# Pairwise products over four batch tiles: reloads of `x_in` moved to the Activation queue, counted on one semaphore per load, and first and last trips peeled with a credit semaphore for `proj`

A Trainium2 kernel in raw Bass, reviewed for correctness before it was run.

## The reference

~~~python
import numpy as np
import jax
import jax.numpy as jnp
def _softmax(x, axis=-1):
    return jax.nn.softmax(x, axis=axis)
def _gelu(x):
    return jax.nn.gelu(x, approximate=True)
def _silu(x):
    return jax.nn.silu(x)
def _sigmoid(x):
    return jax.nn.sigmoid(x)
def _layernorm(x, axis=-1, eps=1e-05):
    m = jnp.mean(x, axis=axis, keepdims=True)
    v = jnp.var(x, axis=axis, keepdims=True)
    return (x - m) / jnp.sqrt(v + eps)
def _scatter_add(tgt, idx, src, axis=0):
    return tgt.at[idx].add(src)
def _segment_sum(src, seg, n):
    return jax.ops.segment_sum(src, seg, n)
kernel_name = 'mk_rec_standalone_d1_rec_r8_252215'
def setup_inputs(seed: int=0):
    np.random.seed(seed)
    _w = jnp.asarray
    def _rec_inputs():
        import jax
        import jax.numpy as jnp
        _rk = jax.random.key(seed)
        r_x = -0.000123307 + 1.00004 * jax.random.normal(jax.random.fold_in(_rk, 1), (512, 40, 128), jnp.float32)
        return r_x
    r_x = _rec_inputs()
    def _L0_rec_setup():
        import jax, jax.numpy as jnp
        import numpy as np
        NUM_FEAT = 40
        EMBED_DIM = 128
        BATCH = 256
        _I, _J = np.triu_indices(NUM_FEAT, k=1)
        PAIR_I = jnp.asarray(_I, dtype=jnp.int32)
        PAIR_J = jnp.asarray(_J, dtype=jnp.int32)
        key = jax.random.key(seed)
        k1, k2 = jax.random.split(key)
        x = jax.random.normal(k1, (BATCH, NUM_FEAT, EMBED_DIM), dtype=jnp.float32)
        W = jax.random.normal(k2, (EMBED_DIM, EMBED_DIM), dtype=jnp.float32) * (1.0 / np.sqrt(EMBED_DIM))
        return {'x': x, 'W': W}
    _L0_rec_all = _L0_rec_setup()
    _L0_rec_in = {k: v for k, v in _L0_rec_all.items() if k in ('W',)}
    del _L0_rec_all
    return {'r_x': r_x, 'L0_rec_W': _L0_rec_in['W']}
def reference(r_x, L0_rec_W):
    import jax
    import jax.numpy as jnp
    def _L0_rec_ref(x, W):
        import jax, jax.numpy as jnp
        import numpy as np
        NUM_FEAT = 40
        EMBED_DIM = 128
        BATCH = 256
        _I, _J = np.triu_indices(NUM_FEAT, k=1)
        PAIR_I = jnp.asarray(_I, dtype=jnp.int32)
        PAIR_J = jnp.asarray(_J, dtype=jnp.int32)
        proj = jnp.einsum('bnd,ed->bne', x, W)
        out = proj[:, PAIR_I, :] * proj[:, PAIR_J, :]
        return out
    y = _L0_rec_ref(r_x, L0_rec_W)
    return y
_drawn_inputs = setup_inputs
def setup_inputs(seed=0):
    import zlib
    import numpy as np
    out = dict(_drawn_inputs(seed))
    spreads = {}
    factors = {}
    for name, (base, spread) in spreads.items():
        noise = np.random.default_rng([zlib.crc32(name.encode()), seed]).standard_normal(out[name].shape)
        drawn = base * np.exp(spread * noise) if base else spread * noise
        out[name] = jnp.asarray(drawn.astype(out[name].dtype))
    for name, factor in factors.items():
        out[name] = (out[name] * factor).astype(out[name].dtype)
    return out
~~~

## The kernel before

This version passed the check below.

~~~python
import numpy as np
import concourse.bass as bass
from concourse import mybir
from contextlib import ExitStack
P = 128
FEATURES = 40
DIM = 128
PAIRS = FEATURES * (FEATURES - 1) // 2
FIRST_PAIR = [i * (FEATURES - 1) - i * (i - 1) // 2 for i in range(FEATURES)]
LOAD_FEATURES = 8
LOADS = FEATURES // LOAD_FEATURES
GROUP = 4
GROUPS = FEATURES // GROUP
GROUPS_PER_LOAD = LOAD_FEATURES // GROUP
CHUNK = 39
CHUNKS = PAIRS // CHUNK
SLOTS = 5
ROUNDS = CHUNKS // SLOTS
assert LOADS * LOAD_FEATURES == FEATURES and GROUPS * GROUP == FEATURES
assert CHUNKS * CHUNK == PAIRS and ROUNDS * SLOTS == CHUNKS and GROUPS % 2 == 0
def load_range(load):
    return FEATURES - (load + 1) * LOAD_FEATURES, FEATURES - load * LOAD_FEATURES
def group_range(group):
    return FEATURES - (group + 1) * GROUP, FEATURES - group * GROUP
def chunk_range(chunk):
    return PAIRS - (chunk + 1) * CHUNK, PAIRS - chunk * CHUNK
def chunk_rows(chunk):
    low, high = chunk_range(chunk)
    rows = []
    for i in reversed(range(FEATURES - 1)):
        a, b = max(low, FIRST_PAIR[i]), min(high, FIRST_PAIR[i + 1])
        if a < b:
            rows.append((i, i + 1 + a - FIRST_PAIR[i], b - a, a - low))
    return rows
def pairwise_products(nc, x, w, out):
    fp32 = mybir.dt.float32
    ALU = mybir.AluOpType
    tiles = x.shape[0] // P
    assert x.shape[0] == tiles * P
    with ExitStack() as ctx:
        def sbuf(name, shape):
            return ctx.enter_context(nc.sbuf_tensor(name, shape, fp32))
        def psum(name, shape):
            return ctx.enter_context(nc.psum_tensor(name, shape, fp32))
        def sem(name):
            return ctx.enter_context(nc.semaphore(name))
        x_in = sbuf("x_in", [P, FEATURES, DIM])
        proj = sbuf("proj", [P, 2, FEATURES, DIM])
        products = [sbuf(f"products{s}", [P, CHUNK, DIM]) for s in range(SLOTS)]
        x_turned = [sbuf(f"x_turned{k}", [DIM, GROUP, P]) for k in range(2)]
        w_in = sbuf("w_in", [DIM, DIM])
        w_turned = sbuf("w_turned", [DIM, DIM])
        identity = sbuf("identity", [P, P])
        turned_ps = [psum(f"turned_ps{k}", [DIM, GROUP, P]) for k in range(2)]
        proj_ps = [psum(f"proj_ps{k}", [P, GROUP, DIM]) for k in range(2)]
        w_ps = psum("w_ps", [DIM, DIM])
        w_loaded = sem("w_loaded")
        x_loaded = [sem(f"x_loaded{k}") for k in range(LOADS)]
        x_reloaded = [sem(f"x_reloaded{k}") for k in range(LOADS)]
        identity_zeroed = sem("identity_zeroed")
        identity_made = sem("identity_made")
        w_in_ps = sem("w_in_ps")
        w_ready = sem("w_ready")
        group_turned = sem("group_turned")
        x_turned_ready = sem("x_turned_ready")
        group_projected = sem("group_projected")
        proj_ready = sem("proj_ready")
        chunk_ready = sem("chunk_ready")
        tile_multiplied = sem("tile_multiplied")
        stored = [sem(f"stored{s}") for s in range(SLOTS)]
        block = ctx.enter_context(nc.Block())
        @block.sync
        def _(sp):
            for load in range(LOADS):
                a, b = load_range(load)
                sp.dma_start(x_in[:, a:b, :], x[0:P, a:b, :]).then_inc(x_loaded[load], 16)
            with sp.Fori(0, tiles) as tile:
                for chunk in range(CHUNKS):
                    a, b = chunk_range(chunk)
                    sp.wait_ge(chunk_ready, tile * CHUNKS + (chunk + 1))
                    sp.nop(nofuse=True)
                    sp.dma_start(out[bass.ds(tile * P, P), a:b, :],
                                 products[chunk % SLOTS][:, :, :]).then_inc(stored[chunk % SLOTS], 16)
            for slot in range(SLOTS):
                sp.wait_ge(stored[slot], 16 * tiles * ROUNDS)
        @block.gpsimd
        def _(pool):
            pool.memset(identity[:, :], 0.0).then_inc(identity_zeroed, 1)
            pool.wait_ge(identity_zeroed, 1)
            pool.affine_select(out=identity[:, :], in_=identity[:, :], compare_op=ALU.not_equal, fill=1.0,
                               base=0, pattern=[[-1, P]], channel_multiplier=1).then_inc(identity_made, 1)
            with pool.Fori(1, tiles) as tile:
                for load in range(LOADS):
                    a, b = load_range(load)
                    pool.wait_ge(group_turned, tile * GROUPS + ((load + 1) * GROUPS_PER_LOAD - GROUPS))
                    pool.dma_start(x_in[:, a:b, :], x[bass.ds(tile * P, P), a:b, :]).then_inc(x_reloaded[load], 16)
        @block.tensor
        def _(pe):
            pe.wait_ge(identity_made, 1)
            pe.wait_ge(w_loaded, 16)
            pe.transpose(w_ps[:, :], w_in[:, :], identity[:, :]).then_inc(w_in_ps, 1)
            pe.wait_ge(w_ready, 1)
            with pe.Fori(0, tiles) as tile:
                def turn(group):
                    if group % GROUPS_PER_LOAD == 0:
                        pe.wait_ge(x_loaded[group // GROUPS_PER_LOAD], 16)
                        pe.wait_ge(x_reloaded[group // GROUPS_PER_LOAD], 16 * tile)
                    a, b = group_range(group)
                    for n in range(a, b):
                        last = pe.transpose(turned_ps[group % 2][:, n - a, :], x_in[:, n, :], identity[:, :])
                    last.then_inc(group_turned, 1)
                def project(group):
                    pe.wait_ge(x_turned_ready, tile * GROUPS + (group + 1))
                    if group >= 2:
                        pe.wait_ge(proj_ready, tile * GROUPS + (group - 1))
                    for k in range(GROUP):
                        last = pe.matmul(proj_ps[group % 2][:, k, :], x_turned[group % 2][:, k, :], w_turned[:, :],
                                         start=True, stop=True)
                    last.then_inc(group_projected, 1)
                turn(0)
                for group in range(1, GROUPS):
                    turn(group)
                    project(group - 1)
                project(GROUPS - 1)
                pe.wait_ge(proj_ready, tile * GROUPS + GROUPS)
        @block.scalar
        def _(act):
            act.dma_start(w_in[:, :], w).then_inc(w_loaded, 16)
            act.wait_ge(w_in_ps, 1)
            act.copy(w_turned[:, :], w_ps[:, :]).then_inc(w_ready, 1)
            with act.Fori(0, tiles) as tile:
                def carry_turned(group):
                    act.wait_ge(group_turned, tile * GROUPS + (group + 1))
                    act.copy(x_turned[group % 2][:, :, :], turned_ps[group % 2][:, :, :]).then_inc(x_turned_ready, 1)
                def carry_projected(group):
                    a, b = group_range(group)
                    act.wait_ge(group_projected, tile * GROUPS + (group + 1))
                    act.copy(proj[:, tile % 2, a:b, :], proj_ps[group % 2][:, :, :]).then_inc(proj_ready, 1)
                carry_turned(0)
                for group in range(1, GROUPS):
                    carry_turned(group)
                    carry_projected(group - 1)
                carry_projected(GROUPS - 1)
                act.wait_ge(tile_multiplied, tile)
        @block.vector
        def _(dve):
            with dve.Fori(0, tiles) as tile:
                groups_here = 0
                for chunk in range(CHUNKS):
                    dve.wait_ge(stored[chunk % SLOTS], 16 * ROUNDS * tile + 16 * (chunk // SLOTS))
                    rows = chunk_rows(chunk)
                    for i, j, count, place in rows:
                        group = (FEATURES - 1 - i) // GROUP
                        if group >= groups_here:
                            groups_here = group + 1
                            dve.wait_ge(proj_ready, tile * GROUPS + groups_here)
                        last = dve.tensor_tensor(
                            products[chunk % SLOTS][:, place:place + count, :],
                            proj[:, tile % 2, i:i + 1, :].broadcast_to([P, count, DIM]),
                            proj[:, tile % 2, j:j + count, :], ALU.mult)
                    last.then_inc(chunk_ready, 1)
                dve.wait_ge(chunk_ready, tile * CHUNKS + CHUNKS)
                dve.sem_inc(tile_multiplied, 1)
_INS = ["r_x", "L0_rec_W"]
def kernel(**inputs):
    import concourse.bacc as _bacc
    from concourse.bass_utils import run_bass_kernel_spmd as _run
    nc = _bacc.Bacc("TRN2", target_bir_lowering=False, num_devices=1)
    arrays, args = {}, []
    for name in _INS:
        a = np.ascontiguousarray(inputs[name])
        arrays[f"in_{name}_dram"] = a
        args.append(nc.dram_tensor(f"in_{name}_dram", a.shape, mybir.dt.from_np(a.dtype), kind="ExternalInput").ap())
    shape = (inputs["r_x"].shape[0], PAIRS, DIM)
    args.append(nc.dram_tensor("out_dram", shape, mybir.dt.float32, kind="ExternalOutput").ap())
    pairwise_products(nc, *args)
    r = _run(nc, [arrays], core_ids=[0])
    return r.results[0]["out_dram"]
~~~

## The change

The kernel projects 40 features per sample through W and multiplies every feature pair, streaming 128-sample tiles across the engines. This version issues the next tile's loads from the Scalar engine as soon as it has seen the matching transposes finish, so the Pool loop goes away and `x_loaded` counts first loads and reloads alike. `proj_free` starts with two credits, one per half of `proj`, and the Vector engine returns one after each tile. The Scalar engine's last tile and the Vector engine's first tile are peeled, so that neither needless loads nor needless waits are emitted.

~~~diff
--- before.py
+++ after.py
@@ -31,8 +31,12 @@
         a, b = max(low, FIRST_PAIR[i]), min(high, FIRST_PAIR[i + 1])
         if a < b:
             rows.append((i, i + 1 + a - FIRST_PAIR[i], b - a, a - low))
     return rows
+def group_of(i):
+    return (FEATURES - 1 - i) // GROUP
+def groups_for(chunk):
+    return group_of(chunk_rows(chunk)[-1][0]) + 1 if chunk >= 0 else 0
 def pairwise_products(nc, x, w, out):
     fp32 = mybir.dt.float32
     ALU = mybir.AluOpType
     tiles = x.shape[0] // P
@@ -55,9 +59,8 @@
         proj_ps = [psum(f"proj_ps{k}", [P, GROUP, DIM]) for k in range(2)]
         w_ps = psum("w_ps", [DIM, DIM])
         w_loaded = sem("w_loaded")
         x_loaded = [sem(f"x_loaded{k}") for k in range(LOADS)]
-        x_reloaded = [sem(f"x_reloaded{k}") for k in range(LOADS)]
         identity_zeroed = sem("identity_zeroed")
         identity_made = sem("identity_made")
         w_in_ps = sem("w_in_ps")
         w_ready = sem("w_ready")
@@ -65,9 +68,9 @@
         x_turned_ready = sem("x_turned_ready")
         group_projected = sem("group_projected")
         proj_ready = sem("proj_ready")
         chunk_ready = sem("chunk_ready")
-        tile_multiplied = sem("tile_multiplied")
+        proj_free = sem("proj_free")
         stored = [sem(f"stored{s}") for s in range(SLOTS)]
         block = ctx.enter_context(nc.Block())
         @block.sync
         def _(sp):
@@ -88,13 +91,8 @@
             pool.memset(identity[:, :], 0.0).then_inc(identity_zeroed, 1)
             pool.wait_ge(identity_zeroed, 1)
             pool.affine_select(out=identity[:, :], in_=identity[:, :], compare_op=ALU.not_equal, fill=1.0,
                                base=0, pattern=[[-1, P]], channel_multiplier=1).then_inc(identity_made, 1)
-            with pool.Fori(1, tiles) as tile:
-                for load in range(LOADS):
-                    a, b = load_range(load)
-                    pool.wait_ge(group_turned, tile * GROUPS + ((load + 1) * GROUPS_PER_LOAD - GROUPS))
-                    pool.dma_start(x_in[:, a:b, :], x[bass.ds(tile * P, P), a:b, :]).then_inc(x_reloaded[load], 16)
         @block.tensor
         def _(pe):
             pe.wait_ge(identity_made, 1)
             pe.wait_ge(w_loaded, 16)
@@ -102,10 +100,9 @@
             pe.wait_ge(w_ready, 1)
             with pe.Fori(0, tiles) as tile:
                 def turn(group):
                     if group % GROUPS_PER_LOAD == 0:
-                        pe.wait_ge(x_loaded[group // GROUPS_PER_LOAD], 16)
-                        pe.wait_ge(x_reloaded[group // GROUPS_PER_LOAD], 16 * tile)
+                        pe.wait_ge(x_loaded[group // GROUPS_PER_LOAD], 16 * tile + 16)
                     a, b = group_range(group)
                     for n in range(a, b):
                         last = pe.transpose(turned_ps[group % 2][:, n - a, :], x_in[:, n, :], identity[:, :])
                     last.then_inc(group_turned, 1)
@@ -127,41 +124,62 @@
         def _(act):
             act.dma_start(w_in[:, :], w).then_inc(w_loaded, 16)
             act.wait_ge(w_in_ps, 1)
             act.copy(w_turned[:, :], w_ps[:, :]).then_inc(w_ready, 1)
-            with act.Fori(0, tiles) as tile:
-                def carry_turned(group):
-                    act.wait_ge(group_turned, tile * GROUPS + (group + 1))
-                    act.copy(x_turned[group % 2][:, :, :], turned_ps[group % 2][:, :, :]).then_inc(x_turned_ready, 1)
-                def carry_projected(group):
-                    a, b = group_range(group)
-                    act.wait_ge(group_projected, tile * GROUPS + (group + 1))
-                    act.copy(proj[:, tile % 2, a:b, :], proj_ps[group % 2][:, :, :]).then_inc(proj_ready, 1)
-                carry_turned(0)
+            def carry_turned(tile, group):
+                act.wait_ge(group_turned, tile * GROUPS + (group + 1))
+                act.copy(x_turned[group % 2][:, :, :], turned_ps[group % 2][:, :, :]).then_inc(x_turned_ready, 1)
+            def load_next(tile, load):
+                a, b = load_range(load)
+                act.dma_start(x_in[:, a:b, :], x[bass.ds((tile + 1) * P, P), a:b, :]).then_inc(x_loaded[load], 16)
+            def carry_projected(tile, group):
+                a, b = group_range(group)
+                act.wait_ge(group_projected, tile * GROUPS + (group + 1))
+                act.copy(proj[:, tile % 2, a:b, :], proj_ps[group % 2][:, :, :]).then_inc(proj_ready, 1)
+            with act.Fori(0, tiles - 1) as tile:
+                act.wait_ge(proj_free, tile + 1)
+                carry_turned(tile, 0)
                 for group in range(1, GROUPS):
-                    carry_turned(group)
-                    carry_projected(group - 1)
-                carry_projected(GROUPS - 1)
-                act.wait_ge(tile_multiplied, tile)
+                    carry_turned(tile, group)
+                    if group % GROUPS_PER_LOAD == GROUPS_PER_LOAD - 1:
+                        load_next(tile, group // GROUPS_PER_LOAD)
+                    carry_projected(tile, group - 1)
+                carry_projected(tile, GROUPS - 1)
+            act.wait_ge(proj_free, tiles)
+            carry_turned(tiles - 1, 0)
+            for group in range(1, GROUPS):
+                carry_turned(tiles - 1, group)
+                carry_projected(tiles - 1, group - 1)
+            carry_projected(tiles - 1, GROUPS - 1)
         @block.vector
         def _(dve):
-            with dve.Fori(0, tiles) as tile:
-                groups_here = 0
+            def multiply_chunk(tile, chunk):
+                slot = chunk % SLOTS
+                first_group = groups_for(chunk - 1)
+                for i, j, count, place in chunk_rows(chunk):
+                    group = group_of(i)
+                    if group >= first_group:
+                        first_group = group + 1
+                        dve.wait_ge(proj_ready, tile * GROUPS + (group + 1))
+                    last = dve.tensor_tensor(
+                        products[slot][:, place:place + count, :],
+                        proj[:, tile % 2, i:i + 1, :].broadcast_to([P, count, DIM]),
+                        proj[:, tile % 2, j:j + count, :], ALU.mult)
+                last.then_inc(chunk_ready, 1)
+            def give_back(tile):
+                dve.wait_ge(chunk_ready, tile * CHUNKS + CHUNKS)
+                dve.sem_inc(proj_free, 1)
+            dve.sem_inc(proj_free, 2)
+            for chunk in range(CHUNKS):
+                if chunk >= SLOTS:
+                    dve.wait_ge(stored[chunk % SLOTS], 16 * (chunk // SLOTS))
+                multiply_chunk(0, chunk)
+            give_back(0)
+            with dve.Fori(1, tiles) as tile:
                 for chunk in range(CHUNKS):
                     dve.wait_ge(stored[chunk % SLOTS], 16 * ROUNDS * tile + 16 * (chunk // SLOTS))
-                    rows = chunk_rows(chunk)
-                    for i, j, count, place in rows:
-                        group = (FEATURES - 1 - i) // GROUP
-                        if group >= groups_here:
-                            groups_here = group + 1
-                            dve.wait_ge(proj_ready, tile * GROUPS + groups_here)
-                        last = dve.tensor_tensor(
-                            products[chunk % SLOTS][:, place:place + count, :],
-                            proj[:, tile % 2, i:i + 1, :].broadcast_to([P, count, DIM]),
-                            proj[:, tile % 2, j:j + count, :], ALU.mult)
-                    last.then_inc(chunk_ready, 1)
-                dve.wait_ge(chunk_ready, tile * CHUNKS + CHUNKS)
-                dve.sem_inc(tile_multiplied, 1)
+                    multiply_chunk(tile, chunk)
+                give_back(tile)
 _INS = ["r_x", "L0_rec_W"]
 def kernel(**inputs):
     import concourse.bacc as _bacc
     from concourse.bass_utils import run_bass_kernel_spmd as _run
~~~

## The check

The check is the build for the chip, then a run in the instruction-level simulator with its race detector on. The run must end, and the outputs must be finite and agree with the reference within bounds. The ways it can end:

A. it passes
B. a data race: two accesses to the same memory (SBUF, PSUM or DRAM) that nothing orders, a PSUM bank conflict among them
C. a semaphore race: a wait that different increments can meet, or an increment or clear that is not ordered with a wait and can change what the wait sees
D. deadlock or hang: instructions wait on each other for ever, whether the build finds the cycle, the simulator stops, or the run times out
E. NaN or inf turns up in an output or on the way
F. wrong values: finite, but they differ from the reference by more than the check allows
G. a read of memory that was never written or still holds another tile's data, or an access out of bounds
H. the build refuses the kernel: no space, an operand or instruction that the hardware rules do not allow, or a check of the builder such as low-precision accumulation
I. the chip stops the program with an error

## The review, before the run

Numbers used: 4 tiles, 5 loads of 8 features, 10 groups of 4, 20 chunks, 5 slots, 4 rounds.

**`x_in` reload (least trusted).** PE reads `x_in`, and the DMA from `load_next` overwrites it. The call follows `carry_turned(tile, group)` for groups 1, 3, 5, 7 and 9, giving loads 0 to 4. That carry waits `group_turned >= tile*10 + group + 1`, so both groups of the load have been transposed.

The DMA has no wait of its own and relies on the wait in front of the preceding `act.copy`. If that wait is fused into the copy, the question is whether the sequencer can run the DMA first. The Trainium skill's PSUM page says the sequencer waits for earlier instructions to be dispatched, though not completed. A dispatched copy has met its wait, and the DMA does not touch the copy's data, so the order holds.

The source offset is `(tile + 1) * P` with tile at most 2, so rows end at 512, in bounds.

**`x_loaded`.** SP adds 16, then ACT adds 16 in each of three trips, for a final 64. PE waits `16 * tile + 16`, which is 16, 32, 48, 64. Two queues now feed one semaphore, so an early partial count could be dangerous. However, each ACT DMA is issued only after `group_turned`, which PE raises after passing the previous `x_loaded` wait. Two increments of one semaphore are never in flight together, and the same chain orders the two writes of `x_in`.

**`proj` and `proj_free`.** ACT writes half `tile % 2` and must follow the multiplications of tile-2. After `sem_inc(proj_free, 2)` and `give_back(tile-2)` the value is at least tile+1, which is the wait. Tile 0 needs 1 and tile 1 needs 2, both from the initial credit. Tile 2 needs 3, after `give_back(0)`. The peeled tile 3 needs `tiles` = 4, after `give_back(1)`.

Only DVE increments this semaphore, so every threshold is met by one definite increment. `give_back` waits `chunk_ready >= tile*20 + 20` first, so the products have completed. An increment of 2 through `sem_inc` is new, but it is an ordinary amount argument.

**DVE reads of `proj`.** `groups_for(chunk - 1)` takes the lowest i of the previous chunk, hence its highest group. The groups still to be awaited are therefore those the old running counter gave. Chunk 0 starts at 0 and waits for group 0 on every tile. Rows descend by one, so no group is skipped, and j > i needs no later group.

**`products` slots.** In tile 0, chunks 0–4 have no earlier store. Later chunks wait `16 * (chunk // SLOTS)`, which equals the earlier uses of the slot. From tile 1 the wait is `64*tile + 16*(chunk // 5)`, correct again. SP's final waits of 256 match 16 stores per slot.

**PSUM and `x_turned`.** The order is unchanged. `turn(g)` follows `project(g-2)`, which waited on the copy out. `carry_turned(g)` follows `carry_projected(g-2)`. `project` waits on `proj_ready`, and the tile ends with a full `proj_ready` wait. Each 2 KiB tensor fills one bank; five banks are used.

**Deadlock.** ACT in tile t needs DVE only through tile t-2. PE in tile t needs loads that ACT issued in tile t-1 before its last `carry_projected`. DVE's first credit precedes all its waits. No cycle was found. In the peeled tile 3, ACT issues no load and PE expects none beyond 64.

**Shapes and build.** Python-integer tiles 0 and 3 select halves 0 and 1 with the same operand shapes as the register index. SP already issues a register-addressed HWDGE store; ACT's load is the same kind. `w_loaded` is separate.

**Numerics and coverage.** The arithmetic, the chunk rows and every output row are unchanged. Nothing is read before it is written.

Chances: A 88%, B 3%, C 3%, D 2%, E 0.5%, F 1%, G 0.5%, H 1.5%, I 0.5%.

Forecast: A

## The result

The version passed the check.

## Why

The pass agrees with an ordering chain that can be read from the code for each resource that changed. There are 4 tiles, 5 loads, 10 groups and 20 chunks.

**Reload of `x_in`.** PE's transposes read it and the ACT load overwrites it. `load_next` stands after `carry_turned(tile, group)` for odd groups only. For load L that carry waits `group_turned` at `tile * GROUPS + (group + 1)`, which is 10·tile + 2L + 2. PE is the only engine that raises `group_turned`, once per group on the last of its four transposes. Both groups of load L have therefore been read. With the call at even groups, half of the load's features could have been overwritten before their transposes.

**`x_loaded`.** SP's first load and three ACT loads add 16 each. PE's `16 * tile + 16` asks for 16, 32, 48 and 64. In ACT's program order a reload comes only after a wait which shows that PE has passed the previous threshold and transposed that load, so at most one load per semaphore is in flight if that wait holds the reload back. This also orders SP's write of `x_in` before ACT's. Had the threshold been `16 * tile`, PE could have read unloaded data in tile 0 and the old tile's data later.

**Last tile.** The ACT loop stops at `tiles - 1`, so the largest source offset is (2 + 1)·128 = 384 and the rows end at 512. Had the peeled tile called `load_next` too, it would have started at row 512, past the end of `x`.

**`proj`.** Before writing tile t, ACT waits for `proj_free` at t + 1, and at `tiles` = 4 for the peeled tile 3. DVE gives 2 credits, then one per tile after `dve.wait_ge(chunk_ready, tile * CHUNKS + CHUNKS)`. Tiles 0 and 1 use the starting credits; tiles 2 and 3 need tiles 0 and 1 multiplied. This is the same distance as the old `tile_multiplied` wait at the end of each trip. Three starting credits would have let tile 2 overwrite half 0 while DVE might still read it. No starting credit would have hung the kernel: ACT waits for DVE's first return, and DVE waits for ACT's `proj_ready`.

**DVE's waits on `proj_ready`.** `groups_for(chunk - 1)` rebuilds the old running counter. Chunk 0 covers i = 38 down to 31 and three pairs of i = 30, so its last group is 2 and `groups_for(0)` is 3, as before. Chunk 1 begins inside i = 30 and needs no new wait for it. The operand `proj[..., j, ...]` has j above i, so its group is never later.

**`products`.** In tile 0 the first five chunks use fresh slots. Later chunks wait `16 * (chunk // SLOTS)`, the number of earlier stores to the slot times 16. From tile 1 the old formula stands.

**What the evidence does not settle.** One pass of this version is shown. None of the slips above was run, and no timing is shown. How a wait placed before `act.copy` is encoded, and so by what mechanism it holds back the load issued after the copy, is not shown; the pass shows only that the check accepted that order.

## On a chip

The reload has no wait of its own and follows a wait that stands before an `act.copy`; if that wait travels with the copy, a chip could issue the load early, since the Trainium skill's "Advanced Engine Details and Errata" describes an engine instruction being pushed into its queue before its semaphore wait is listed, while control instructions run in the sequencer. Whether a load issued from ACT is held back there is not stated, and no chip run is shown.

## The review in hindsight

The forecast was right. The deciding step was the chain on `x_loaded`: "each ACT DMA is issued only after `group_turned`, which PE raises after passing the previous `x_loaded` wait." If the load is held until that count, the chain covers the two writers from different queues and the shared semaphore, and the overwrite of `x_in` as well, because the count takes in both groups of the load. The credit count for `proj_free`, worked out tile by tile, settled the writes of `proj`.

One step was weaker than its wording. The review says "A dispatched copy has met its wait" and leans on the PSUM page, which says only that the sequencer waits for dispatch and not for completion. It does not say that dispatch comes after the wait. The order of steps in the Trainium skill's "Advanced Engine Details and Errata" leaves room for the opposite reading. The code raises the question as well: the store on SP places `sp.nop(nofuse=True)` between its wait and its `dma_start`, while `load_next` has nothing of the kind. The purpose of that nop is not stated, and the old Pool reload, whose wait stood directly before its `dma_start`, had none. The review chose the right place to trust least, but closed it with a claim that its source does not carry.

## What to carry to other kernels

When loads move to another engine's queue, find the wait that now stands before each load, check that its count covers the last reader of the buffer, and check whether that wait holds the load itself or may travel with an instruction in between. When two queues raise one semaphore and a wait asks for the first load's count alone, show that the second load is issued only after a consumer has passed the first load's full count. When a loop is peeled or a credit semaphore replaces a counter, write the thresholds out for every trip, the first and last included, and compare them with the buffer's depth.
